# A change to a kernel

A Trainium2 kernel in raw Bass. Each change is traced through the code before it is run; then its result is given, and at the end why.

## The inputs

From the reference program:

~~~python
kernel_name = 'mk_gnn_preln_d2_gnn_r8_747c07'
~~~

The reference program's inputs, by name, type and shape:

~~~text
x: float32 [12500, 64]
src: int32 [200000]
dst: int32 [200000]
edge_attr_64: float32 [200000, 64]
L0_gnn_W_l: float32 [64, 256]
L0_gnn_b_l: float32 [256]
L0_gnn_W_r: float32 [64, 256]
L0_gnn_b_r: float32 [256]
L0_gnn_W_e: float32 [64, 256]
L0_gnn_att: float32 [4, 64]
L0_gnn_bias: float32 [64]
L0_gnn_gamma: float32 [64]
L0_gnn_beta: float32 [64]
L1_gnn_w_l: float32 [64, 64]
L1_gnn_w_r: float32 [64, 64]
L1_gnn_b: float32 [64]
~~~

## The kernel

This version passes the check below. Parts that the changes do not touch are left out, as marked.

~~~python
import numpy as np
N, E, F, H = 12500, 200000, 64, 4
NB = 98
NP = NB * 128
NT = 1563
NS = 1664
G = 128
NIT = NS // G
NHALF = NS // 16
WC = 66
MC = H * WC
AC = 329
CH = NS * 128 // 32
BIGNEG = -1.0e30
def build(nc, x, src_t, dst_t, dfirst, ea, w_l, b_l, w_r, b_r, w_e, rep, bias, v_l, v_r, cst, trow, out):
    import concourse.bass as bass
    from concourse import mybir
    f32, bf16, i32 = mybir.dt.float32, mybir.dt.bfloat16, mybir.dt.int32
    ALU, ACT, AX = mybir.AluOpType, mybir.ActivationFunctionType, mybir.AxisListType
    ds = bass.ds
    V, A, P, Q, S = nc.vector, nc.scalar, nc.tensor, nc.gpsimd, nc.sync
    def sb(name, shape, dt=f32):
        return nc.alloc_sbuf_tensor(name, shape, dt).ap()
    def dram(name, shape, dt=f32):
        return nc.dram_tensor(name, shape, dt, kind="Internal").ap()
    BIG = sb("BIG", [128, 26000 + NS * 4])
    AL = sb("AL", [128, NS * 4])
    LM = BIG[:, 26000:26000 + NS * 4]
    X0, SCR = BIG[:, 13000:13000 + NB * F], BIG[:, 19300:19300 + NB * F]
    X = AL[:, 0:NB * F]
    C = sb("C", [128, 128 + 128 + 13 + 2])
    ident, iota, sidx, padm = C[:, 0:128], C[:, 128:256], C[:, 256:269], C[:, 269:270]
    pidx = C[:, 270:271]
    Wz = sb("Wz", [128, MC])
    Wzs = sb("Wzs", [128, MC])
    Wr = sb("Wr", [65, MC])
    Wb = sb("Wb", [1, 2, MC])
    a8 = sb("a8", [128, MC])
    REP = sb("REP", [128, 256 + 192])
    W2 = sb("W2", [128, F])
    Wl2 = sb("Wl2", [128, 2, F])
    Wb5 = sb("Wb5", [5, F])
    allone = sb("allone", [128, 128])
    ones = allone[0:1, :]
    zall = sb("zall", [128, 16, 2, F])
    zo = sb("zo", [128, 2, 256])
    tmp = sb("tmp", [128, MC])
    oh = sb("oh", [128, 4, 4, 128])
    mS = sb("mS", [128, 4, 16], i32)
    mR = sb("mR", [128, 4, 16])
    alq = sb("alq", [128, 2, 64])
    lmS = sb("lmS", [128, 4, 64])
    sm = sb("sm", [128, 17, NB])
    bT = sm.rearrange("p k b -> p (k b)")[0:1, 0:NS].bitcast(i32)
    sc2 = sb("sc2", [128, 3])
    rc = sb("rc", [128, NB])
    rb = sb("rb", [128, 12, AC])
    rbf_ = rb.rearrange("p s c -> p (s c)")
    rB = rbf_[:, 0:2048].bitcast(bf16).rearrange("p (h s e) -> p h s e", h=2, e=128)
    ohT = rbf_[:, 2048:3072].rearrange("p (q s n) -> p q s n", q=2, n=128)
    hw = rbf_[:, 0:2048].rearrange("p (g h f) -> p g h f", h=4, f=F)
    PS = nc.alloc_psum_tensor("PS", [128, 8, 512], f32).ap()
    hD = dram("hD", [NP, F])
    h2D = dram("h2D", [NP, F])
    keyD = dram("keyD", [1, NS * 128 + 2])
    metaS = dram("metaS", [NHALF + 2, 128, 16], i32)
    metaR = dram("metaR", [NHALF + 2, 128, 16])
    relD = dram("relD", [NHALF + 1, 16 * 128], bf16)
    tabD = dram("tabD", [2, NS], i32)
    zD = dram("zD", [NS // 4, 128, 8 * F])
    lmD = dram("lmD", [NHALF + 2, 128, 64])
    class Tick:
        def __init__(self, name):
            self.s, self.n = nc.alloc_semaphore(name), 0
        def on(self, ins, k=1):
            ins.then_inc(self.s, k)
            self.n += k
            return ins
        def wait(self, *engines):
            for e in engines:
                e.wait_ge(self.s, self.n)
    class Flow:
        def __init__(self, name):
            self.s, self.n, self.eng = nc.alloc_semaphore(name), 0, None
        def take(self, eng, k=1):
            assert self.eng in (None, eng)
            self.eng = eng
            self.n += k
            eng.wait_ge(self.s, self.n)
        def close(self):
            if self.n:
                self.eng.wait_ge(self.s, self.n).then_inc(self.s, -self.n)
            self.n, self.eng = 0, None
    def take1(eng, sem):
        eng.wait_ge(sem, 1).then_inc(sem, -1)
    def close(*flows):
        for f in flows:
            f.close()
    sv, sa, sp, sg = Tick("sv"), Tick("sa"), Tick("sp"), Tick("sg")
    nsem = [0]
    def dsem():
        nsem[0] += 1
        return Tick(f"d{nsem[0]}")
    def dma(eng, o, i, t):
        t.on(eng.dma_start(o, i), 16)
    def v(ins):
        sv.on(ins)
        sv.wait(V)
    def barrier():
        nc.all_engine_barrier()
    def bc(ap, shape):
        return ap.to_broadcast(shape)
    dW, dC, dX, dT = dsem(), dsem(), dsem(), dsem()
    X03, X3 = (t.rearrange("p (b f) -> p b f", f=F) for t in (X0, X))
    dma(S, X03, x.rearrange("(b p) f -> p b f", p=128), dX)
    dma(A, C, cst, dC)
    dF = LM[0:1, 4800:4800 + NT].bitcast(i32)
    dma(A, dF, dfirst, dT)
    TR = LM[0:1, 0:NT]
    dma(A, TR, trow, dT)
    def by_head(t, rows):
        return t[rows, :].rearrange("p (h c) -> p h c", c=WC)
    Wz4, Wr4 = by_head(Wz, slice(0, 128)), by_head(Wr, slice(0, 65))
    a84 = by_head(a8, slice(0, 128))
    Wb4 = Wb.rearrange("p t (h c) -> p t h c", c=WC)
    dma(S, REP, rep, dW)
    dma(S, Wz4[0:64, :, 0:F], w_l.rearrange("k (h f) -> k h f", f=F), dW)
    dma(S, Wz4[64:128, :, 0:F], w_e.rearrange("k (h f) -> k h f", f=F), dW)
    dma(S, Wr4[0:64, :, 0:F], w_r.rearrange("k (h f) -> k h f", f=F), dW)
    dma(S, Wb4[:, 0, :, 0:F], b_l.rearrange("(o h f) -> o h f", o=1, f=F), dW)
    dma(S, Wb4[:, 1, :, 0:F], b_r.rearrange("(o h f) -> o h f", o=1, f=F), dW)
    dma(S, W2[0:64, :], v_l, dW)
    dma(S, W2[64:128, :], v_r, dW)
    for h in range(H):
        dma(S, Wl2[(h % 2) * 64:(h % 2) * 64 + 64, h // 2, :], w_l[:, h * F:(h + 1) * F], dW)
    dma(S, Wb5[0:4, :], b_l.rearrange("(h f) -> h f", f=F), dW)
    dma(S, Wb5[4:5, :], bias.rearrange("(o f) -> o f", o=1), dW)
    sg.on(Q.memset(allone, 1.0))
    sg.on(Q.memset(a84[:, :, 64:65], 1.0))
    sg.on(Q.memset(a84[:, :, 65:66], -1.0))
    pad = zall[0:1, 0, 0, 0:1]
    sg.on(Q.memset(pad, -5.0))
    dK = dsem()
    sg.wait(S)
    dma(S, keyD[:, 0:1], pad, dK)
    dma(S, keyD[:, NS * 128 + 1:NS * 128 + 2], pad, dK)
    TB, CMP = BIG[:, 0:2048], BIG[:, 2048:2048 + NT]
    dT.wait(V)
    dC.wait(V, P)
    prow, fbi = LM[0:1, 1600:1600 + NT], LM[0:1, 3200:3200 + NT].bitcast(i32)
    v(V.tensor_scalar(fbi, dF, 7, None, ALU.arith_shift_right))
    v(V.tensor_copy(prow, fbi))
    v(V.tensor_tensor(prow, prow, TR, ALU.add))
    v(V.memset(prow[:, 0:1], 0.0))
    sv.wait(P)
    sg.wait(P)
    for c in range(4):
        w = min(512, NT - 512 * c)
        sp.on(P.matmul(PS[:, c, 0:w], ones, prow[:, 512 * c:512 * c + w], start=True, stop=True))
    sp.wait(A)
    for c in range(4):
        w = min(512, NT - 512 * c)
        sa.on(A.copy(TB[:, 512 * c:512 * c + w], PS[:, c, 0:w]))
    sa.wait(V)
    cnt, bst, b128, eoff, bcl = (sm[:, i, 0:13] for i in range(11, 16))
    for k in range(13):
        v(V.tensor_scalar(CMP, TB[:, 0:NT], sidx[:, k:k + 1], None, ALU.is_le))
        v(V.tensor_reduce(cnt[:, k:k + 1], CMP, AX.X, ALU.add))
    v(V.tensor_scalar(cnt, cnt, -1.0, None, ALU.add))
    v(V.tensor_tensor(bst, sidx, cnt, ALU.subtract))
    v(V.tensor_scalar(b128, bst, 128.0, None, ALU.mult))
    v(V.tensor_scalar(bcl, bst, float(NB - 1), None, ALU.min))
    v(V.tensor_scalar(eoff, cnt, 128.0, None, ALU.mult))
    tI = sb("tI", [128, 3, 13], i32)
    v(V.tensor_copy(tI[:, 0, :], cnt))
    v(V.tensor_copy(tI[:, 1, :], bcl))
    v(V.tensor_copy(tI[:, 2, :], eoff))
    sv.wait(Q, S)
    dG, dB = dsem(), dsem()
    dI = AL[:, 0:NS].bitcast(i32).rearrange("p (k e) -> p k e", e=128)
    sI = AL[:, NS:2 * NS].bitcast(i32).rearrange("p (k e) -> p k e", e=128)
    for k in range(13):
        for o, t in ((dI, dst_t), (sI, src_t)):
            dG.on(Q.indirect_dma_start(o[:, k, :], None, t,
                                       bass.IndirectOffsetOnAxis(tI[:, 0, k:k + 1], 0)), 16)
    with nc.allow_non_contiguous_dma(reason="two small tables, once"):
        for r in range(2):
            dma(S, tabD[r, :].rearrange("(k p) -> p k", p=128), tI[:, 1 + r, :], dB)
    dB.wait(S)
    dG.wait(V)
    REL = BIG[:, 0:NS].rearrange("p (k e) -> p k e", e=128)
    SF = BIG[:, NS:2 * NS]
    DF = BIG[:, 2 * NS:3 * NS].rearrange("p (k e) -> p k e", e=128)
    V1, V2 = BIG[:, 3 * NS:4 * NS], BIG[:, 4 * NS:5 * NS]
    v(V.tensor_copy(SF, AL[:, NS:2 * NS].bitcast(i32)))
    v(V.tensor_copy(BIG[:, 2 * NS:3 * NS], AL[:, 0:NS].bitcast(i32)))
    for k in range(13):
        sv.on(V.tensor_scalar(REL[:, k, :], DF[:, k, :], b128[:, k:k + 1], None, ALU.subtract))
    sv.wait(V, P)
    RELf, DFf = BIG[:, 0:NS], BIG[:, 2 * NS:3 * NS]
    RB = BIG[:, 7 * NS:7 * NS + NS // 2].bitcast(bf16)
    v(V.tensor_copy(RB, RELf))
    sv.wait(S)
    dM = dsem()
    dma(S, relD[0:NHALF].rearrange("(k a) (b e) -> (a b) k e", a=8, e=128), RB.rearrange("p (k e) -> p k e", e=128), dM)
    dma(S, relD[NHALF:NHALF + 1].rearrange("a (b e) -> (a b) e", e=128), RB[0:16, 0:128], dM)
    v(V.tensor_scalar(V1, RELf, 0.0, None, ALU.is_ge))
    v(V.scalar_tensor_tensor(V2, RELf, 127.0, V1, ALU.is_le, ALU.mult))
    v(V.scalar_tensor_tensor(V1, DFf, 1.0, V2, ALU.add, ALU.mult))
    v(V.tensor_scalar(V2, V1, -1.0, None, ALU.add))
    sv.wait(S)
    dma(S, keyD[:, 1:1 + NS * 128].rearrange("o (k p e) -> (o p) k e", p=128, e=128),
        V2.rearrange("p (k e) -> p k e", e=128), dK)
    MR, MS = BIG[:, 5 * NS:6 * NS], BIG[:, 6 * NS:7 * NS].bitcast(i32)
    for which, frm, to in ((0, RELf, MR), (1, SF, MS)):
        for k in range(13):
            bk = which * 4 + k // 4
            sp.on(P.transpose(PS[:, bk, (k % 4) * 128:(k % 4) * 128 + 128], frm[:, k * 128:k * 128 + 128], ident))
        sp.wait(V)
        for q in range(4):
            w = min(512, NS - 512 * q)
            sv.on(V.tensor_copy(to[:, 512 * q:512 * q + w], PS[:, which * 4 + q, 0:w]))
    sv.wait(S)
    MR3 = MR.rearrange("p (a c) -> p a c", c=16)
    dma(S, metaR[0:NHALF].rearrange("a p c -> p a c"), MR3, dM)
    dma(S, metaR[NHALF:NHALF + 2].rearrange("a p c -> p a c"), MR3[:, 0:2, :], dM)
    MS3 = MS.rearrange("p (a c) -> p a c", c=16)
    dma(S, metaS[0:NHALF].rearrange("a p c -> p a c"), MS3, dM)
    dma(S, metaS[NHALF:NHALF + 2].rearrange("a p c -> p a c"), MS3[:, 0:2, :], dM)
    dM.wait(S)
    dK.wait(S)
    dW.wait(V, P)
    sg.wait(V)
    lin = sm[:, 5, 0:4]
    prod = tmp[:, 0:256].rearrange("p (h f) -> p h f", f=F)
    attv = REP[:, 0:256].rearrange("p (h f) -> p h f", f=F)
    def extend(w4, n):
        v(V.tensor_tensor(prod[0:n], w4[:, :, 0:F], attv[0:n], ALU.mult))
        v(V.tensor_reduce(lin[0:n], prod[0:n], AX.X, ALU.add))
        v(V.tensor_scalar(w4[:, :, 64], lin[0:n], 0.2, None, ALU.mult))
        v(V.tensor_scalar(w4[:, :, 65], lin[0:n], -0.2, None, ALU.mult))
    v(V.tensor_scalar(a84[:, :, 0:F], attv, 0.8, None, ALU.mult))
    v(V.tensor_tensor(Wb4[:, 0, :, 0:F], Wb4[:, 0, :, 0:F], Wb4[:, 1, :, 0:F], ALU.add))
    extend(Wz4, 128)
    extend(Wr4[0:64], 64)
    extend(Wb4[:, 0, :, :], 1)
    v(V.tensor_copy(Wr[64:65, :], Wb[:, 0, :]))
    v(V.tensor_copy(Wzs, Wz))
    v(V.tensor_tensor(Wzs[0:64, :], Wzs[0:64, :], Wr[0:64, :], ALU.add))
    v(V.tensor_scalar(Wl2, Wl2, 0.25, None, ALU.mult))
    v(V.tensor_scalar(Wb5[0:4, :], Wb5[0:4, :], 0.25, None, ALU.mult))
    def layernorm_relu(xin, hout, s3, t0):
        mean, var, rstd = sm[:, t0, :], sm[:, t0 + 1, :], sm[:, t0 + 2, :]
        v(V.tensor_reduce(mean, xin, AX.X, ALU.add))
        v(V.tensor_scalar(mean, mean, 1.0 / F, None, ALU.mult))
        v(V.tensor_tensor(hout, xin, bc(mean.unsqueeze(2), [128, NB, F]), ALU.subtract))
        sv.wait(A)
        sa.on(A.activation(s3, hout, ACT.Square))
        sa.wait(V)
        v(V.tensor_reduce(var, s3, AX.X, ALU.add))
        v(V.tensor_scalar(var, var, 1.0 / F, 1e-5, ALU.mult, ALU.add))
        sv.wait(A)
        sa.on(A.activation(var, var, ACT.Sqrt))
        sa.wait(V)
        v(V.reciprocal(rstd, var))
        v(V.tensor_scalar(hout, hout, 0.0, None, ALU.max))
        v(V.tensor_tensor(hout, hout, bc(rstd.unsqueeze(2), [128, NB, F]), ALU.mult))
    dX.wait(V)
    H0 = AL[:, 0:NB * F]
    H03 = H0.rearrange("p (b f) -> p b f", f=F)
    layernorm_relu(X03, H03, SCR.rearrange("p (b f) -> p b f", f=F), 8)
    sv.wait(S, P)
    dH = dsem()
    dma(S, hD.rearrange("(b p) f -> p b f", p=128), H03, dH)
    barrier()
    hT = zo.rearrange("p t c -> p (t c)")[0:65, :].rearrange("p (t c) -> p t c", c=128)
    sv.on(V.memset(hT[64:65, :, :], 1.0))
    sv.wait(P)
    at = {}
    for b in range(NB + 1):
        if b < NB:
            if b >= 2:
                P.wait_ge(sa.s, at["copy", b - 2])
            sp.on(P.transpose(PS[0:64, b % 2, 0:128], H03[:, b, :], ident))
            if b >= 4:
                A.wait_ge(sp.s, at["mul", b - 4])
            sp.wait(A)
            sa.on(A.copy(hT[0:64, b % 4, :], PS[0:64, b % 2, 0:128]))
            at["copy", b] = sa.n
        if b >= 1:
            b -= 1
            P.wait_ge(sa.s, at["copy", b])
            if b >= 4:
                P.wait_ge(sv.s, at["out", b - 4])
            sp.on(P.matmul(PS[:, 2 + b % 4, 0:MC], hT[:, b % 4, :], Wr, start=True, stop=True))
            at["mul", b] = sp.n
            sp.wait(V)
            sv.on(V.tensor_copy(BIG[:, b * MC:(b + 1) * MC], PS[:, 2 + b % 4, 0:MC]))
            at["out", b] = sv.n
    sv.wait(S)
    dma(S, bT, tabD[0:1, :], dB)
    dB.wait(S, V, P)
    dH.wait(S, Q)
    barrier()
    def sems(name, n):
        return [nc.alloc_semaphore(f"{name}{i}") for i in range(n)]
    def flows(name, n):
        return [Flow(f"{name}{i}") for i in range(n)]
    NQ = G // 4
    hs = sems("hs", 8)
    assert [q.num for q in hs] == list(range(hs[0].num, hs[0].num + 8))
    es, st, ms, mr, mb, mf = flows("es", 4), flows("st", 4), flows("ms", 4), flows("mr", 4), flows("mb", 2), flows("mf", 2)
    gf, t_rdy, zo_rdy, oh_rdy, m_rdy, dv_done, go, fin = flows("p1_", 8)
    Q.inc_swdge_sem(hs, [64] * 8, mode="add")
    for q in st:
        S.sem_inc(q.s, 16)
    S.sem_inc(mf[1].s, 1)
    S.sem_inc(dv_done.s, 4)
    def load_src(row, slot):
        S.dma_start(mS[:, slot, :], metaS[row, :, :].rearrange("a p c -> (a p) c")).then_inc(ms[slot].s, 16)
    msf = Flow("msf")
    S.sem_inc(msf.s, 2)
    for half in range(2):
        load_src(ds(half, 1), half)
    barrier()
    def load_rel_turned(row, p):
        S.dma_start(rB[:, p, :, :].rearrange("p s e -> p (s e)"),
                    relD[row, :].rearrange("a c -> (a c)").partition_broadcast(128)).then_inc(mb[p].s, 16)
    class Table:
        def __init__(self, eng, tab, i, name, top):
            self.eng, self.tab, self.i, self.top = eng, tab, i, top
            self.regs = [eng.alloc_register(f"{name}{j}") for j in range(16)]
        def __call__(self, j):
            if j % 16 == 0:
                self.eng.load(self.regs, self.tab[0:1, ds(self.i * G + j, 16)])
            return self.eng.snap(self.regs[j % 16], min_val=0, max_val=self.top)
    def ahead(eng, ap):
        eng.lower_ap(ap)
        return ap
    def load_rel(row, slot):
        S.dma_start(mR[:, slot, :], metaR[row, :, :].rearrange("a p c -> (a p) c")).then_inc(mr[slot].s, 16)
    def onehots(q):
        if q % 4 == 0:
            mrv.take(V)
        k = q % 4
        return V.tensor_tensor(oh[:, q % 4, :, :], bc(iota.unsqueeze(1), [128, 4, 128]),
                               bc(mR[:, (q // 4) % 4, 4 * k:4 * k + 4].unsqueeze(2), [128, 4, 128]), ALU.is_equal)
    def onehot(eng, q, k):
        j = 4 * (q % 4) + k
        return eng.tensor_scalar(oh[:, q % 4, k, :], iota, mR[:, (q // 4) % 4, j:j + 1], None, ALU.is_equal)
    def onehots_turned(q):
        p = (q // 4) % 2
        if q % 4 == 0:
            mb[p].take(V, 16)
        k = q % 4
        return V.tensor_scalar(ohT[:, q % 2, :, :], rB[:, p, 4 * k:4 * k + 4, :], pidx, None, ALU.is_equal)
    load_rel_turned(ds(0, 1), 0)
    for q in range(2):
        onehots_turned(q).then_inc(oh_rdy.s, 1)
    close(mb[0])
    with nc.Fori(0, NIT) as i:
        et = Table(S, tabD[1:2, :], i, "e", NT * 128 - 128)
        for j in range(G):
            if j % 16 == 12:
# ... lines 365 to 373 left out
        for j in range(G):
# ... lines 375 to 379 left out
            if j % 4 == 0:
                gf.take(Q)
            Q.indirect_dma_start(zall[:, j % 16, 0, :], None, hD,
                                 bass.IndirectOffsetOnAxis(mS[:, (j // 16) % 4, j % 16:j % 16 + 1], 0)
                                 ).then_inc(hs[q % 8], 16)
        pt = Table(P, bT, i, "pb", NB - 1)
        def turn(p):
            for j in (2 * p, 2 * p + 1):
                if j % 16 == 0:
                    take1(P, go.s)
                if j % 4 == 0:
                    P.wait_ge(hs[(j // 4) % 8], 64)
                    es[(j // 4) % 4].take(P, 64)
                ins = P.transpose(PS[:, p % 2, (j % 2) * 128:(j % 2) * 128 + 128],
                                  zall[:, j % 16, :, :].rearrange("p t f -> p (t f)"), ident)
            ins.then_inc(t_rdy.s, 1)
        def products(j):
            xr = ahead(P, BIG[:, ds(pt(j) * MC, MC)])
            if j % 4 == 0:
                oh_rdy.take(P)
            dv_done.take(P)
            if j % 2 == 0:
                zo_rdy.take(P)
            m = PS[:, 2 + j % 4, 0:MC]
            P.matmul(m, zo[:, (j // 2) % 2, (j % 2) * 128:(j % 2) * 128 + 128], Wz, start=True, stop=False)
            P.matmul(m, ohT[:, (j // 4) % 2, j % 4, :], xr, start=False, stop=True).then_inc(m_rdy.s, 1)
        turn(0)
        for p in range(G // 2):
# ... lines 408 to 411 left out
        for p in range(G // 2):
            t_rdy.take(A)
            A.copy(zo[:, p % 2, :], PS[:, p % 2, 0:256]).then_inc(zo_rdy.s, 1)
            if p % 2 == 1:
                q = p // 2
# ... lines 417 to 419 left out
        def keep_alpha(half):
            V.tensor_copy(AL[:, ds(i * (4 * G) + 64 * half, 64)], alq[:, half % 2, :])
        for j in range(G):
            m_rdy.take(V)
# ... lines 424 to 429 left out
            for h in range(H):
                m = PS[:, 2 + j % 4, h * WC:(h + 1) * WC]
                k = V.scalar_tensor_tensor(m, m, 0.0, a84[:, h, :], ALU.max, ALU.mult,
                                           accum_out=alq[:, (j // 16) % 2, 4 * (j % 16) + h:4 * (j % 16) + h + 1])
            k.then_inc(dv_done.s, 1)
            if j % 16 == 15:
# ... lines 436 to 441 left out
    for q in st:
        S.wait_ge(q.s, 16)
    D, Fl, AT = BIG[:, 0:CH + 2], BIG[:, 6660:6660 + CH + 1], BIG[:, 13320:13320 + CH]
    dD = dsem()
    kf = keyD[0, :]
    for h in range(4):
# ... lines 448 to 452 left out
    def move(q, o, i):
        if q % 2:
            sa.on(A.copy(o, i))
        else:
            sv.on(V.tensor_copy(o, i))
# ... lines 458 to 472 left out
    B = D[:, 0:CH]
# ... lines 474 to 477 left out
        def d(ap):
            return ap[:, ::-1] if backwards else ap
# ... lines 480 to 504 left out
    FWD = LM
# ... lines 506 to 517 left out
    for q in range(26):
        frm, to = (AT, AL4) if q < 13 else (B, LM4)
# ... lines 520 to 524 left out
        for r in range(4):
            c = 4 * k + r
            sp.on(P.transpose(PS[:, q % 4, r * 128:r * 128 + 128], frm[:, c * 128:c * 128 + 128], ident))
        sp.wait(A if q % 2 else V)
        move(q, to[:, 4 * k:4 * k + 4, :, :], PS[:, q % 4, :].rearrange("p (c j h) -> p c j h", c=4, h=4))
        marks.append((sv.n, sa.n))
    sv.wait(S)
    sa.wait(S)
    dL = dsem()
    LM3 = LM.rearrange("p (a c) -> p a c", c=64)
    dma(S, lmD[0:NHALF].rearrange("a p c -> p a c"), LM3, dL)
    dma(S, lmD[NHALF:NHALF + 2].rearrange("a p c -> p a c"), LM3[:, 0:2, :], dL)
# ... lines 537 to 539 left out
    sa.wait(V)
    sg.on(Q.memset(rb[:, :, 264:265], 1.0))
    sg.on(Q.memset(BIG[:, 16000:26000], 0.0))
    sg.wait(P)
    v(V.memset(BIG[:, 0:16000], 0.0))
    dL.wait(V, S)
    v(V.memset(BIG[:, 26000:32300], 0.0))
    hb = zall.rearrange("p (q s) t f -> p q s t f", s=4)
    hq, ml = flows("hq", 4), flows("ml", 4)
    o2_rdy, hx, hz, x_rdy, px_rdy, ag_rdy, rbf, hbf, c2_acc, lm_st, mrf, mrv, mrq = flows("p2_", 13)
    def load_maxima(row, slot):
        S.dma_start(lmS[:, slot, :], lmD[row, :, :].rearrange("a p c -> (a p) c")).then_inc(ml[slot].s, 16)
# ... lines 552 to 568 left out
    with nc.Fori(0, NIT) as i:
# ... lines 570 to 583 left out
        for q in range(NQ):
            k = q % 4
            alq4 = ahead(A, AL[:, ds(i * (4 * G) + 16 * q, 16)].rearrange("p (s h) -> p s h", h=4))
            rbf.take(A, {0: 2, 2: 0}.get(q, 1))
            r = rb[:, 4 * (q % 3):4 * (q % 3) + 4, :]
            A.copy(r[:, :, 256:260], alq4).then_inc(hx.s, 1)
            if k == 0:
                ml[(q // 4) % 4].take(A, 16)
            A.copy(r[:, :, 260:264], lmS[:, (q // 4) % 4, 16 * k:16 * k + 16].rearrange("p (s h) -> p s h", h=4)
                   ).then_inc(lm_st.s, 1)
            hq[k].take(A, 16)
            A.copy(r[:, :, 265:329], hb[:, k, :, 1, :]).then_inc(hz.s, 1)
            lm_st.take(A)
            for n in range(4):
                ins = A.activation(r[:, n, 192:256], hb[:, k, n, 0, :], ACT.Copy, scale=r[:, n, 259:260])
            ins.then_inc(x_rdy.s, 1)
        for q in range(NQ):
# ... lines 601 to 606 left out
            Q.tensor_tensor(r[:, :, 0:192].rearrange("p s (h f) -> p s h f", f=F),
                            bc(hb[:, q % 4, :, 0, :].unsqueeze(2), [128, 4, 3, F]),
                            bc(r[:, :, 256:259].unsqueeze(3), [128, 4, 3, F]), ALU.mult).then_inc(px_rdy.s, 1)
        for j in range(G):
            if j % 4 == 0:
# ... lines 612 to 615 left out
            P.matmul(PS[:, j % 8, 0:AC], oh[:, (j // 4) % 4, j % 4, :], rb[:, 4 * ((j // 4) % 3) + j % 4, :],
                     start=True, stop=True).then_inc(ag_rdy.s, 1)
        vt = Table(V, bT, i, "wb", NB - 1)
        for j in range(G):
            a = ahead(V, BIG[:, ds(vt(j) * AC, AC)])
            if j % 4 == 3:
                ag_rdy.take(V)
# ... lines 623 to 625 left out
            else:
                c2_acc.take(V)
                ag_rdy.take(V)
            V.tensor_tensor(a, a, PS[:, j % 8, 0:AC], ALU.add).then_inc(c2_acc.s, 1)
            if j % 16 == 9:
                mrv.take(V)
# ... lines 632 to 637 left out
        S.wait_ge(ml[half].s, 16)
    S.sem_inc(mrv.s, 1)
    barrier()
    ACC = BIG[:, 0:NB * AC].rearrange("p (b c) -> p b c", c=AC)
    es3 = ACC[:, :, 265:329]
    den, Mx, ct = ACC[:, :, 256:260], ACC[:, :, 260:264], ACC[:, :, 264]
    SM = sm
    ac1 = SM[:, 1, :]
    def sm4(k):
        return SM[:, k:k + 4, :].rearrange("p k b -> p (k b)").rearrange("p (b h) -> p b h", h=4)
    as4, w4 = sm4(2), sm4(6)
    v(V.tensor_scalar(rc, ct, 1.0, None, ALU.max))
    v(V.reciprocal(rc, rc))
    v(V.tensor_scalar(ac1, ct, 1.0, -1.0, ALU.min, ALU.add))
    v(V.tensor_scalar(ac1, ac1, -BIGNEG, None, ALU.mult))
    v(V.tensor_tensor(Mx, Mx, bc(ac1.unsqueeze(2), [128, NB, 4]), ALU.add))
    GB = 7
    NG = NB // GB
    zg = AL[:, 0:2 * GB * 128].rearrange("p (t g c) -> p t g c", t=2, c=128)
    hDv = hD.rearrange("(b p) f -> p b f", p=128)
    dZ = [dsem(), dsem()]
    z4 = zo.rearrange("p t (u c) -> p (t u) c", c=128)
    at = {}
    def self_loop_inputs(g):
        t, bs = g % 2, slice(g * GB, (g + 1) * GB)
        if g >= 2:
            S.wait_ge(sp.s, at["turn", (g - 1) * GB - 1])
            V.wait_ge(sp.s, at["turn", (g - 1) * GB - 1])
        dma(S, zg[:, t, :, 0:F], hDv[:, bs, :], dZ[t])
        sv.on(V.tensor_tensor(zg[:, t, :, F:128], es3[:, bs, :], bc(rc[:, bs].unsqueeze(2), [128, GB, F]), ALU.mult))
        at["in", g] = sv.n, dZ[t].n
    sp.on(P.matmul(PS[:, 7, 0:MC], ones, Wb[:, 0, :], start=True, stop=True))
    sp.wait(V)
    v(V.tensor_copy(tmp, PS[:, 7, 0:MC]))
    self_loop_inputs(0)
    for b in range(NB + 1):
        if b < NB:
            g, u = b // GB, b % GB
            if u == 0:
                if g + 1 < NG:
                    self_loop_inputs(g + 1)
                P.wait_ge(sv.s, at["in", g][0])
                P.wait_ge(dZ[g % 2].s, at["in", g][1])
            if b >= 2:
                P.wait_ge(sa.s, at["copy", b - 2])
            sp.on(P.transpose(PS[:, b % 2, 0:128], zg[:, g % 2, u, :], ident))
            at["turn", b] = sp.n
            if b >= 4:
                A.wait_ge(sp.s, at["mul", b - 4])
            sp.wait(A)
            sa.on(A.copy(z4[:, b % 4, :], PS[:, b % 2, 0:128]))
            at["copy", b] = sa.n
        if b >= 1:
            b -= 1
            m = PS[:, 2 + b % 6, 0:MC]
            if b >= 6:
                P.wait_ge(sv.s, at["sum", b - 6])
            P.wait_ge(sa.s, at["copy", b])
            sp.on(P.matmul(m, z4[:, b % 4, :], Wzs, start=True, stop=True))
            at["mul", b] = sp.n
            sp.wait(V)
            v(V.tensor_tensor(m, m, tmp, ALU.add))
            for h in range(H):
                w = slice(h * WC, (h + 1) * WC)
                k = V.scalar_tensor_tensor(m[:, w], m[:, w], 0.0, a84[:, h, :], ALU.max, ALU.mult,
                                           accum_out=as4[:, b, h:h + 1])
            sv.on(k)
            at["sum", b] = sv.n
    sv.wait(V)
    v(V.tensor_tensor(w4, Mx, as4, ALU.max))
    v(V.tensor_tensor(Mx, Mx, w4, ALU.subtract))
    v(V.tensor_tensor(as4, as4, w4, ALU.subtract))
    sv.wait(A)
    sa.on(A.activation(Mx, Mx, ACT.Exp))
    sa.on(A.activation(as4, as4, ACT.Exp))
    sa.wait(V)
    v(V.tensor_tensor(den, den, Mx, ALU.mult))
    v(V.tensor_tensor(den, den, as4, ALU.add))
    v(V.tensor_scalar(w4, den, 1e-16, None, ALU.add))
    v(V.reciprocal(w4, w4))
    v(V.tensor_tensor(Mx, Mx, w4, ALU.mult))
    v(V.tensor_tensor(as4, as4, w4, ALU.mult))
    v(V.tensor_tensor(den, den, w4, ALU.mult))
    ow = sm4(10)
    v(V.tensor_copy(ow, Mx))
# ... lines 723 to 725 left out
    at = {}
    def own_inputs(g):
        t = g % 2
        if g >= 2:
            S.wait_ge(sg.s, at["own", (g - 1) * GB - 1])
        dma(S, zg[:, t, :, 0:F], hDv[:, g * GB:(g + 1) * GB, :], dZ[t])
        at["in", g] = dZ[t].n
# ... lines 733 to 735 left out
    for b in range(NB + 3):
        if b < NB:
# ... lines 738 to 742 left out
            if b >= 8:
                Q.wait_ge(sv.s, at["agg", b - 8])
            sg.on(Q.tensor_tensor(hw[:, b % 8], bc(zg[:, g % 2, u, 0:F].unsqueeze(1), [128, 4, F]),
                                  bc(as4[:, b, :].unsqueeze(2), [128, 4, F]), ALU.mult))
            at["own", b] = sg.n
            a = ACC[:, b, 0:256]
            a4 = a.rearrange("p (h f) -> p h f", f=F)
            v(V.tensor_tensor(a4, a4, bc(ow[:, b, :].unsqueeze(2), [128, H, F]), ALU.mult))
            V.wait_ge(sg.s, at["own", b])
            sv.on(V.tensor_tensor(a, a, hw[:, b % 8].rearrange("p h f -> p (h f)"), ALU.add))
            at["agg", b] = sv.n
            k = b % 2
            if b >= 2:
                P.wait_ge(sa.s, at["copy", b - 2])
            P.wait_ge(sv.s, at["agg", b])
            P.transpose(PS[:, k, 0:128], ACC[:, b, 0:128], ident)
            P.transpose(PS[:, k, 128:256], ACC[:, b, 128:256], ident)
            sp.on(P.transpose(PS[0:5, k, 256:384], ACC[:, b, 256:261], ident))
            at["turn", b] = sp.n
            if b >= 4:
                A.wait_ge(sp.s, at["mul", b - 4])
            A.wait_ge(sp.s, at["turn", b])
            A.copy(aT[:, b % 4, :], PS[:, k, 0:256])
            sa.on(A.copy(a5[:, b % 4, :], PS[0:5, k, 256:384]))
            at["copy", b] = sa.n
        if 1 <= b <= NB:
            c = b - 1
            k, y = c % 4, PS[:, 2 + c % 6, 0:F]
            P.wait_ge(sa.s, at["copy", c])
            if c >= 6:
                P.wait_ge(sv.s, at["out", c - 6])
            P.matmul(y, aT[:, k, 0:128], Wl2[:, 0, :], start=True, stop=False)
            P.matmul(y, aT[:, k, 128:256], Wl2[:, 1, :], start=False, stop=False)
            sp.on(P.matmul(y, a5[:, k, :], Wb5, start=False, stop=True))
            at["mul", c] = sp.n
        if b >= 3:
            c = b - 3
            V.wait_ge(sp.s, at["mul", c])
            sv.on(V.tensor_copy(Y3[:, c, :], PS[:, 2 + c % 6, 0:F]))
            at["out", c] = sv.n
    sv.wait(V)
    sa.wait(V)
    barrier()
    dma(S, X3, x.rearrange("(b p) f -> p b f", p=128), dX)
    YC3, SQ3, Z2 = ACC[:, :, 64:128], ACC[:, :, 128:192], ACC[:, :, 192:320]
    gam, bet, b1 = REP[:, 256:320], REP[:, 320:384], REP[:, 384:448]
    part, mu, sc = rb[:, 0, 0:F], rb[:, 1, 0:F], rb[:, 2, 0:F]
    def total(t3, to, scale):
        v(V.tensor_reduce(part, t3.rearrange("p b f -> p f b"), AX.X, ALU.add))
        sv.wait(P)
        sp.on(P.matmul(PS[:, 0, 0:F], allone, part, start=True, stop=True))
        sp.wait(V)
        v(V.tensor_scalar(to, PS[:, 0, 0:F], scale, None, ALU.mult))
    def whole(ap):
        return bc(ap.unsqueeze(1), [128, NB, F])
    v(V.tensor_scalar(Y3[:, NB - 1, :], Y3[:, NB - 1, :], padm, None, ALU.mult))
    total(Y3, mu, 1.0 / N)
    v(V.tensor_tensor(YC3, Y3, whole(mu), ALU.subtract))
    v(V.tensor_scalar(YC3[:, NB - 1, :], YC3[:, NB - 1, :], padm, None, ALU.mult))
    sv.wait(A)
    sa.on(A.activation(SQ3, YC3, ACT.Square))
    sa.wait(V)
    total(SQ3, sc, 1.0 / N)
    v(V.tensor_scalar(sc, sc, 1e-5, None, ALU.add))
    sv.wait(A)
    sa.on(A.activation(sc, sc, ACT.Sqrt))
    sa.wait(V)
    v(V.reciprocal(sc, sc))
    v(V.tensor_tensor(sc, sc, gam, ALU.mult))
    v(V.tensor_tensor(YC3, YC3, whole(sc), ALU.mult))
    v(V.tensor_tensor(YC3, YC3, whole(bet), ALU.add))
    v(V.tensor_scalar(YC3, YC3, 0.0, None, ALU.max))
    dX.wait(V)
    v(V.tensor_tensor(X3, X3, YC3, ALU.add))
    layernorm_relu(X3, YC3, SQ3, 8)
# ... lines 818 to 827 left out
    Q.inc_swdge_sem(g1, [64] * 8, mode="add")
# ... lines 829 to 832 left out
    with nc.Fori(0, NIT) as i:
# ... lines 834 to 851 left out
        for j in range(G):
# ... lines 853 to 857 left out
            P.matmul(PS[:, j % 8, 0:F], oh[:, (j // 4) % 4, j % 4, :], zall[:, j % 16, 0, :],
                     start=True, stop=True).then_inc(a3_rdy.s, 1)
        vt = Table(V, bT, i, "ub", NB - 1)
        onehots(0).then_inc(o3_rdy.s, 1)
        for j in range(G):
# ... lines 863 to 866 left out
            c3_acc.take(V)
            V.tensor_tensor(a, a, PS[:, j % 8, 0:F], ALU.add).then_inc(c3_acc.s, 1)
            if j % 4 == 3:
                V.sem_inc(gf.s, 1)
# ... lines 871 to 880 left out
    at = {}
    dO = dsem()
    outv = out.rearrange("(b p) f -> p b f", p=128)
    for b in range(NB + 1):
        if b < NB:
            if b >= 2:
                P.wait_ge(sa.s, at["copy", b - 2])
            sp.on(P.transpose(PS[:, b % 2, 0:128], Z2[:, b, :], ident))
            if b >= 4:
                A.wait_ge(sp.s, at["mul", b - 4])
            sp.wait(A)
            sa.on(A.copy(z4[:, b % 4, :], PS[:, b % 2, 0:128]))
            at["copy", b] = sa.n
        if b >= 1:
            b -= 1
            P.wait_ge(sa.s, at["copy", b])
            if b >= 6:
                P.wait_ge(sv.s, at["out", b - 6])
# ... lines 899 to 907 left out
def kernel(**inputs):
# ... lines 909 to 914 left out
    arrays = {
# ... lines 916 to 922 left out
        "rep": np.tile(np.concatenate([a["L0_gnn_att"].reshape(-1), a["L0_gnn_gamma"], a["L0_gnn_beta"],
# ... lines 924 to 928 left out
    arrays["cst"] = np.concatenate([np.eye(128), np.tile(p[None, :], (128, 1)), p[:, None] + 128 * np.arange(13)[None, :],
# ... lines 930 to 933 left out
    aps = [nc.dram_tensor(k, t.shape, mybir.dt.from_np(t.dtype), kind="ExternalInput").ap() for k, t in arrays.items()]
    out = nc.dram_tensor("out", (NP, F), mybir.dt.float32, kind="ExternalOutput").ap()
# ... lines 936 to 939 left out
~~~

## The check

Each version is built for the chip and then run in the instruction-level simulator with its race detector on. The run must end, and the outputs must be finite and agree with the reference within bounds. A version can fail by a data race, a semaphore race, a deadlock, NaN or inf, wrong values, a read of memory that it has not written, or a refusal by the build. The simulator fills memory that was never written with NaN and refuses most reads of bytes that still belong to an earlier tile.

## Change 1, to the kernel above

~~~diff
--- before.py
+++ after.py
@@ -26,15 +26,17 @@
     BIG = sb("BIG", [128, 26000 + NS * 4])
     AL = sb("AL", [128, NS * 4])
     LM = BIG[:, 26000:26000 + NS * 4]
-    X0, SCR = BIG[:, 13000:13000 + NB * F], BIG[:, 19300:19300 + NB * F]
+    X0, SCR = BIG[:, 0:NB * F], BIG[:, NB * F:2 * NB * F]
+    def tab(k):
+        return BIG[:, 12544 + k * NS:12544 + (k + 1) * NS]
     X = AL[:, 0:NB * F]
     C = sb("C", [128, 128 + 128 + 13 + 2])
     ident, iota, sidx, padm = C[:, 0:128], C[:, 128:256], C[:, 256:269], C[:, 269:270]
     pidx = C[:, 270:271]
     Wz = sb("Wz", [128, MC])
     Wzs = sb("Wzs", [128, MC])
-    Wr = sb("Wr", [65, MC])
-    Wb = sb("Wb", [1, 2, MC])
+    Wr = sb("Wr", [128, 2, MC])
+    Wb = BIG[0:1, 32070:32070 + 2 * MC].rearrange("p (t c) -> p t c", c=MC)
     a8 = sb("a8", [128, MC])
     REP = sb("REP", [128, 256 + 192])
     W2 = sb("W2", [128, F])
@@ -112,21 +114,26 @@
         return ap.to_broadcast(shape)
     dW, dC, dX, dT = dsem(), dsem(), dsem(), dsem()
     X03, X3 = (t.rearrange("p (b f) -> p b f", f=F) for t in (X0, X))
+    dF = tab(7)[0:1, 0:NT].bitcast(i32)
+    dma(A, dF, dfirst, dT)
+    TR = tab(8)[0:1, 0:NT]
+    dma(S, TR, trow, dT)
+    dma(A, C, cst, dC)
+    dT.wait(S)
     dma(S, X03, x.rearrange("(b p) f -> p b f", p=128), dX)
-    dma(A, C, cst, dC)
-    dF = LM[0:1, 4800:4800 + NT].bitcast(i32)
-    dma(A, dF, dfirst, dT)
-    TR = LM[0:1, 0:NT]
-    dma(A, TR, trow, dT)
     def by_head(t, rows):
         return t[rows, :].rearrange("p (h c) -> p h c", c=WC)
-    Wz4, Wr4 = by_head(Wz, slice(0, 128)), by_head(Wr, slice(0, 65))
+    Wz4 = by_head(Wz, slice(0, 128))
+    Wr4 = Wr.rearrange("p t (h c) -> p t h c", c=WC)
     a84 = by_head(a8, slice(0, 128))
     Wb4 = Wb.rearrange("p t (h c) -> p t h c", c=WC)
     dma(S, REP, rep, dW)
     dma(S, Wz4[0:64, :, 0:F], w_l.rearrange("k (h f) -> k h f", f=F), dW)
     dma(S, Wz4[64:128, :, 0:F], w_e.rearrange("k (h f) -> k h f", f=F), dW)
-    dma(S, Wr4[0:64, :, 0:F], w_r.rearrange("k (h f) -> k h f", f=F), dW)
+    sg.on(Q.memset(Wr, 0.0))
+    sg.wait(S)
+    for t in range(2):
+        dma(S, Wr4[64 * t:64 * t + 64, t, :, 0:F], w_r.rearrange("k (h f) -> k h f", f=F), dW)
     dma(S, Wb4[:, 0, :, 0:F], b_l.rearrange("(o h f) -> o h f", o=1, f=F), dW)
     dma(S, Wb4[:, 1, :, 0:F], b_r.rearrange("(o h f) -> o h f", o=1, f=F), dW)
     dma(S, W2[0:64, :], v_l, dW)
@@ -136,6 +143,8 @@
     dma(S, Wb5[0:4, :], b_l.rearrange("(h f) -> h f", f=F), dW)
     dma(S, Wb5[4:5, :], bias.rearrange("(o f) -> o f", o=1), dW)
     sg.on(Q.memset(allone, 1.0))
+    ONE = tab(1)[:, 0:NT]
+    sg.on(Q.memset(ONE, 1.0))
     sg.on(Q.memset(a84[:, :, 64:65], 1.0))
     sg.on(Q.memset(a84[:, :, 65:66], -1.0))
     pad = zall[0:1, 0, 0, 0:1]
@@ -144,10 +153,10 @@
     sg.wait(S)
     dma(S, keyD[:, 0:1], pad, dK)
     dma(S, keyD[:, NS * 128 + 1:NS * 128 + 2], pad, dK)
-    TB, CMP = BIG[:, 0:2048], BIG[:, 2048:2048 + NT]
+    TB, CMP = tab(0), tab(6)[:, 0:NT]
     dT.wait(V)
     dC.wait(V, P)
-    prow, fbi = LM[0:1, 1600:1600 + NT], LM[0:1, 3200:3200 + NT].bitcast(i32)
+    prow, fbi = tab(9)[0:1, 0:NT], tab(10)[0:1, 0:NT].bitcast(i32)
     v(V.tensor_scalar(fbi, dF, 7, None, ALU.arith_shift_right))
     v(V.tensor_copy(prow, fbi))
     v(V.tensor_tensor(prow, prow, TR, ALU.add))
@@ -162,10 +171,10 @@
         w = min(512, NT - 512 * c)
         sa.on(A.copy(TB[:, 512 * c:512 * c + w], PS[:, c, 0:w]))
     sa.wait(V)
+    sg.wait(V)
     cnt, bst, b128, eoff, bcl = (sm[:, i, 0:13] for i in range(11, 16))
     for k in range(13):
-        v(V.tensor_scalar(CMP, TB[:, 0:NT], sidx[:, k:k + 1], None, ALU.is_le))
-        v(V.tensor_reduce(cnt[:, k:k + 1], CMP, AX.X, ALU.add))
+        v(V.scalar_tensor_tensor(CMP, TB[:, 0:NT], sidx[:, k:k + 1], ONE, ALU.is_le, ALU.mult, accum_out=cnt[:, k:k + 1]))
     v(V.tensor_scalar(cnt, cnt, -1.0, None, ALU.add))
     v(V.tensor_tensor(bst, sidx, cnt, ALU.subtract))
     v(V.tensor_scalar(b128, bst, 128.0, None, ALU.mult))
@@ -177,8 +186,8 @@
     v(V.tensor_copy(tI[:, 2, :], eoff))
     sv.wait(Q, S)
     dG, dB = dsem(), dsem()
-    dI = AL[:, 0:NS].bitcast(i32).rearrange("p (k e) -> p k e", e=128)
-    sI = AL[:, NS:2 * NS].bitcast(i32).rearrange("p (k e) -> p k e", e=128)
+    dI = tab(2).bitcast(i32).rearrange("p (k e) -> p k e", e=128)
+    sI = tab(3).bitcast(i32).rearrange("p (k e) -> p k e", e=128)
     for k in range(13):
         for o, t in ((dI, dst_t), (sI, src_t)):
             dG.on(Q.indirect_dma_start(o[:, k, :], None, t,
@@ -187,18 +196,37 @@
         for r in range(2):
             dma(S, tabD[r, :].rearrange("(k p) -> p k", p=128), tI[:, 1 + r, :], dB)
     dB.wait(S)
+    def layernorm_relu(xin, hout, s3, t0):
+        mean, var, rstd = sm[:, t0, :], sm[:, t0 + 1, :], sm[:, t0 + 2, :]
+        v(V.tensor_reduce(mean, xin, AX.X, ALU.add))
+        v(V.tensor_scalar(mean, mean, 1.0 / F, None, ALU.mult))
+        v(V.tensor_tensor(hout, xin, bc(mean.unsqueeze(2), [128, NB, F]), ALU.subtract))
+        sv.wait(A)
+        sa.on(A.activation(s3, hout, ACT.Square))
+        sa.wait(V)
+        v(V.tensor_reduce(var, s3, AX.X, ALU.add))
+        v(V.tensor_scalar(var, var, 1.0 / F, 1e-5, ALU.mult, ALU.add))
+        sv.wait(A)
+        sa.on(A.activation(var, var, ACT.Sqrt))
+        sa.wait(V)
+        v(V.reciprocal(rstd, var))
+        v(V.scalar_tensor_tensor(hout, hout, 0.0, bc(rstd.unsqueeze(2), [128, NB, F]), ALU.max, ALU.mult))
+    dX.wait(V)
+    H0 = AL[:, 0:NB * F]
+    H03 = H0.rearrange("p (b f) -> p b f", f=F)
+    layernorm_relu(X03, H03, SCR.rearrange("p (b f) -> p b f", f=F), 8)
+    sv.wait(S)
+    dH = dsem()
+    dma(S, hD.rearrange("(b p) f -> p b f", p=128), H03, dH)
     dG.wait(V)
-    REL = BIG[:, 0:NS].rearrange("p (k e) -> p k e", e=128)
-    SF = BIG[:, NS:2 * NS]
-    DF = BIG[:, 2 * NS:3 * NS].rearrange("p (k e) -> p k e", e=128)
-    V1, V2 = BIG[:, 3 * NS:4 * NS], BIG[:, 4 * NS:5 * NS]
-    v(V.tensor_copy(SF, AL[:, NS:2 * NS].bitcast(i32)))
-    v(V.tensor_copy(BIG[:, 2 * NS:3 * NS], AL[:, 0:NS].bitcast(i32)))
+    RELf, SF, DFf, V1, V2 = tab(4), tab(5), tab(6), tab(7), tab(8)
+    REL, DF = (t.rearrange("p (k e) -> p k e", e=128) for t in (RELf, DFf))
+    v(V.tensor_copy(SF, tab(3).bitcast(i32)))
+    v(V.tensor_copy(DFf, tab(2).bitcast(i32)))
     for k in range(13):
         sv.on(V.tensor_scalar(REL[:, k, :], DF[:, k, :], b128[:, k:k + 1], None, ALU.subtract))
     sv.wait(V, P)
-    RELf, DFf = BIG[:, 0:NS], BIG[:, 2 * NS:3 * NS]
-    RB = BIG[:, 7 * NS:7 * NS + NS // 2].bitcast(bf16)
+    RB = BIG[:, 31200:31200 + NS // 2].bitcast(bf16)
     v(V.tensor_copy(RB, RELf))
     sv.wait(S)
     dM = dsem()
@@ -211,7 +239,7 @@
     sv.wait(S)
     dma(S, keyD[:, 1:1 + NS * 128].rearrange("o (k p e) -> (o p) k e", p=128, e=128),
         V2.rearrange("p (k e) -> p k e", e=128), dK)
-    MR, MS = BIG[:, 5 * NS:6 * NS], BIG[:, 6 * NS:7 * NS].bitcast(i32)
+    MR, MS = tab(9), tab(10).bitcast(i32)
     for which, frm, to in ((0, RELf, MR), (1, SF, MS)):
         for k in range(13):
             bk = which * 4 + k // 4
@@ -227,79 +255,60 @@
     MS3 = MS.rearrange("p (a c) -> p a c", c=16)
     dma(S, metaS[0:NHALF].rearrange("a p c -> p a c"), MS3, dM)
     dma(S, metaS[NHALF:NHALF + 2].rearrange("a p c -> p a c"), MS3[:, 0:2, :], dM)
-    dM.wait(S)
-    dK.wait(S)
     dW.wait(V, P)
     sg.wait(V)
     lin = sm[:, 5, 0:4]
     prod = tmp[:, 0:256].rearrange("p (h f) -> p h f", f=F)
     attv = REP[:, 0:256].rearrange("p (h f) -> p h f", f=F)
     def extend(w4, n):
-        v(V.tensor_tensor(prod[0:n], w4[:, :, 0:F], attv[0:n], ALU.mult))
-        v(V.tensor_reduce(lin[0:n], prod[0:n], AX.X, ALU.add))
-        v(V.tensor_scalar(w4[:, :, 64], lin[0:n], 0.2, None, ALU.mult))
-        v(V.tensor_scalar(w4[:, :, 65], lin[0:n], -0.2, None, ALU.mult))
+        v(V.tensor_tensor(prod[n], w4[:, :, 0:F], attv[n], ALU.mult))
+        v(V.tensor_reduce(lin[n], prod[n], AX.X, ALU.add))
+        v(V.tensor_scalar(w4[:, :, 64], lin[n], 0.2, None, ALU.mult))
+        v(V.tensor_scalar(w4[:, :, 65], lin[n], -0.2, None, ALU.mult))
     v(V.tensor_scalar(a84[:, :, 0:F], attv, 0.8, None, ALU.mult))
     v(V.tensor_tensor(Wb4[:, 0, :, 0:F], Wb4[:, 0, :, 0:F], Wb4[:, 1, :, 0:F], ALU.add))
-    extend(Wz4, 128)
-    extend(Wr4[0:64], 64)
-    extend(Wb4[:, 0, :, :], 1)
-    v(V.tensor_copy(Wr[64:65, :], Wb[:, 0, :]))
+    extend(Wz4, slice(0, 128))
+    for t in range(2):
+        extend(Wr4[64 * t:64 * t + 64, t], slice(64 * t, 64 * t + 64))
+    extend(Wb4[:, 0, :, :], slice(0, 1))
     v(V.tensor_copy(Wzs, Wz))
-    v(V.tensor_tensor(Wzs[0:64, :], Wzs[0:64, :], Wr[0:64, :], ALU.add))
+    v(V.tensor_tensor(Wzs[0:64, :], Wzs[0:64, :], Wr[0:64, 0, :], ALU.add))
     v(V.tensor_scalar(Wl2, Wl2, 0.25, None, ALU.mult))
     v(V.tensor_scalar(Wb5[0:4, :], Wb5[0:4, :], 0.25, None, ALU.mult))
-    def layernorm_relu(xin, hout, s3, t0):
-        mean, var, rstd = sm[:, t0, :], sm[:, t0 + 1, :], sm[:, t0 + 2, :]
-        v(V.tensor_reduce(mean, xin, AX.X, ALU.add))
-        v(V.tensor_scalar(mean, mean, 1.0 / F, None, ALU.mult))
-        v(V.tensor_tensor(hout, xin, bc(mean.unsqueeze(2), [128, NB, F]), ALU.subtract))
-        sv.wait(A)
-        sa.on(A.activation(s3, hout, ACT.Square))
-        sa.wait(V)
-        v(V.tensor_reduce(var, s3, AX.X, ALU.add))
-        v(V.tensor_scalar(var, var, 1.0 / F, 1e-5, ALU.mult, ALU.add))
-        sv.wait(A)
-        sa.on(A.activation(var, var, ACT.Sqrt))
-        sa.wait(V)
-        v(V.reciprocal(rstd, var))
-        v(V.tensor_scalar(hout, hout, 0.0, None, ALU.max))
-        v(V.tensor_tensor(hout, hout, bc(rstd.unsqueeze(2), [128, NB, F]), ALU.mult))
-    dX.wait(V)
-    H0 = AL[:, 0:NB * F]
-    H03 = H0.rearrange("p (b f) -> p b f", f=F)
-    layernorm_relu(X03, H03, SCR.rearrange("p (b f) -> p b f", f=F), 8)
-    sv.wait(S, P)
-    dH = dsem()
-    dma(S, hD.rearrange("(b p) f -> p b f", p=128), H03, dH)
     barrier()
-    hT = zo.rearrange("p t c -> p (t c)")[0:65, :].rearrange("p (t c) -> p t c", c=128)
-    sv.on(V.memset(hT[64:65, :, :], 1.0))
+    sp.on(P.matmul(PS[:, 0, 0:MC], ones, Wb[:, 0, :], start=True, stop=True))
+    sp.wait(V)
+    v(V.tensor_copy(tmp, PS[:, 0, 0:MC]))
     sv.wait(P)
+    z4 = zo.rearrange("p t (u c) -> p (t u) c", c=128)
     at = {}
-    for b in range(NB + 1):
-        if b < NB:
-            if b >= 2:
-                P.wait_ge(sa.s, at["copy", b - 2])
-            sp.on(P.transpose(PS[0:64, b % 2, 0:128], H03[:, b, :], ident))
-            if b >= 4:
-                A.wait_ge(sp.s, at["mul", b - 4])
+    for p in range(NB // 2 + 1):
+        if p < NB // 2:
+            if p >= 2:
+                P.wait_ge(sa.s, at["copy", p - 2])
+            sp.on(P.transpose(PS[:, p % 2, 0:128], H0[:, 128 * p:128 * p + 128], ident))
+            if p >= 4:
+                A.wait_ge(sp.s, at["mul", 2 * p - 7])
             sp.wait(A)
-            sa.on(A.copy(hT[0:64, b % 4, :], PS[0:64, b % 2, 0:128]))
-            at["copy", b] = sa.n
-        if b >= 1:
-            b -= 1
-            P.wait_ge(sa.s, at["copy", b])
-            if b >= 4:
-                P.wait_ge(sv.s, at["out", b - 4])
-            sp.on(P.matmul(PS[:, 2 + b % 4, 0:MC], hT[:, b % 4, :], Wr, start=True, stop=True))
-            at["mul", b] = sp.n
-            sp.wait(V)
-            sv.on(V.tensor_copy(BIG[:, b * MC:(b + 1) * MC], PS[:, 2 + b % 4, 0:MC]))
-            at["out", b] = sv.n
+            sa.on(A.copy(z4[:, p % 4, :], PS[:, p % 2, 0:128]))
+            at["copy", p] = sa.n
+        if p >= 1:
+            p -= 1
+            P.wait_ge(sa.s, at["copy", p])
+            for b in (2 * p, 2 * p + 1):
+                if b >= 6:
+                    P.wait_ge(sv.s, at["out", b - 6])
+                m = PS[:, 2 + b % 6, 0:MC]
+                sp.on(P.matmul(m, z4[:, p % 4, :], Wr[:, b % 2, :], start=True, stop=True))
+                at["mul", b] = sp.n
+                sp.wait(V)
+                sv.on(V.tensor_tensor(BIG[:, b * MC:(b + 1) * MC], m, tmp, ALU.add))
+                at["out", b] = sv.n
     sv.wait(S)
     dma(S, bT, tabD[0:1, :], dB)
     dB.wait(S, V, P)
+    dM.wait(S)
+    dK.wait(S)
     dH.wait(S, Q)
     barrier()
     def sems(name, n):
@@ -656,7 +665,6 @@
     zg = AL[:, 0:2 * GB * 128].rearrange("p (t g c) -> p t g c", t=2, c=128)
     hDv = hD.rearrange("(b p) f -> p b f", p=128)
     dZ = [dsem(), dsem()]
-    z4 = zo.rearrange("p t (u c) -> p (t u) c", c=128)
     at = {}
     def self_loop_inputs(g):
         t, bs = g % 2, slice(g * GB, (g + 1) * GB)
@@ -666,9 +674,6 @@
         dma(S, zg[:, t, :, 0:F], hDv[:, bs, :], dZ[t])
         sv.on(V.tensor_tensor(zg[:, t, :, F:128], es3[:, bs, :], bc(rc[:, bs].unsqueeze(2), [128, GB, F]), ALU.mult))
         at["in", g] = sv.n, dZ[t].n
-    sp.on(P.matmul(PS[:, 7, 0:MC], ones, Wb[:, 0, :], start=True, stop=True))
-    sp.wait(V)
-    v(V.tensor_copy(tmp, PS[:, 7, 0:MC]))
     self_loop_inputs(0)
     for b in range(NB + 1):
         if b < NB:
~~~

### Trace

**Step 1. Diff, hunk by hunk.**
- `X0`, `SCR` become BIG 0:6272 and 6272:12544; `tab(k)` is BIG from 12544 + 1664k.
- `Wr` is [128, 2, 264]; `Wb` becomes BIG[0:1, 32070:32598].
- Input DMAs: `dF` in tab(7), `TR` in tab(8), a `dT.wait(S)`, then x.
- Wr: GpSimd memset, `sg.wait(S)`, two w_r loads. ONE is memset in tab(1).
- `TB`/`CMP` are tab(0)/tab(6); `prow`/`fbi` are tab(9)/tab(10). The count uses `accum_out`.
- `dI`/`sI` are tab(2)/tab(3).
- `layernorm_relu` moves ahead of `dG.wait(V)`, with max and mult fused.
- REL, SF, DF, V1, V2 are tab(4) to tab(8); RB is BIG 31200:32032; MR/MS are tab(9)/tab(10).
- `dM.wait(S)` and `dK.wait(S)` move from before the first barrier to after the projection loop.
- `extend` takes a slice; the bias row goes; `tmp` holds the broadcast bias.
- The projection works on block pairs, banks 0-1 and 2-7. The later `z4` and `tmp` code goes.

**Step 2. Addresses.** tab(0) 12544:14208, tab(1) :15872, tab(2) :17536, tab(3) :19200, tab(4) :20864, tab(5) :22528, tab(6) :24192, tab(7) :25856, tab(8) 25856:27520, tab(9) :29184, tab(10) :30848. RB ends at 32032, Wb starts at 32070 and ends at 32598; BIG has 26000 + 6656 = 32656. All are in range and disjoint. SBUF: Wr grows by 1056 bytes and Wb frees 2112, so space shrinks.

**Step 3. Loads at the start.** dT rises to 32 from two DMAs, and both `dT.wait(S)` and `dT.wait(V)` ask for the full 32, so neither passes on partial completion. The memset of Wr is the first sg tick; `sg.wait(S)` holds the w_r loads behind it. Partitions 0:64 of t=0 and 64:128 of t=1 receive w_r; the other halves stay 0.

**Step 4. The count.** Does VectorE read ONE before its memset ends? `sg.wait(V)` stands before the loop over k. The instruction gives (TB <= sidx) * 1, summed into `cnt[:, k:k+1]`, the same accumulator form that the edge loop uses with `a84`. TB is written for columns 0:1563, and 1563 are read. The counts are unchanged.

**Step 5. The gathers beside the layernorm.** The indirect DMAs write tab(2) and tab(3), from 15872 to 19200. The layernorm touches BIG 0:12544, AL 0:6272 and sm rows 8, 9, 10. `b128` is sm row 13 and `cnt` row 11, so nothing is lost. `dX.wait(V)` covers x. ScalarE's Square and Sqrt are bracketed by `sv.wait(A)` and `sa.wait(V)`. The fused last op computes max(h, 0) * rstd, as before. The H0 store follows `sv.wait(S)`; AL is only read in the projection, and `dH.wait(S, Q)` comes after it.

**Step 6. Reuse of the tabs.** DF falls on CMP, V1 on dF, V2 on TR, MR on prow, MS on fbi. prow was read by TensorE, whose results reached VectorE through `sp.wait(A)` and `sa.wait(V)`. The others had VectorE readers, or for CMP only a VectorE write, finished through `v`, whose `sv.wait(V)` follows each op. No old reader is left open.

**Step 7. Weights and bias.** `Wr4[64:128, 1]` has shape [64, 4, 66], and `prod`, `attv` and `lin` take partitions 64:128, so both SBUF inputs start in the same quadrant. `extend` on Wb fills columns 64 and 65, so `Wb[:, 0, :]` is wholly written before the matmul with `ones` (K = 1). `tmp` was scratch for `prod`; the copy from bank 0 comes after the last extend. The printed lines do not overwrite tmp before the self-loop phase; the omitted ones are not judged.

**Step 8. Projection, first trips.** p=0: transpose of H0[:, 0:128] to bank 0, after `sv.wait(P)` has covered the tmp copy out of bank 0. Rows 0:64 are block 0 features, rows 64:128 block 1. Next trip: matmuls b=0 and b=1 with Wr[:, 0] and Wr[:, 1], banks 2 and 3; the zero halves remove the wrong block. VectorE adds tmp, with one PSUM input, and writes BIG 0:264 and 264:528.

Middle, p=4: ScalarE reuses z4 slot 0, last read by matmuls 0 and 1, and waits for `at["mul", 1]` = 2*4-7. b=6 reuses bank 2 after `at["out", 0]`. Bank 0 at p=2 follows `at["copy", 0]`. Each PSUM bank is therefore handed over through a semaphore.

Last: the pair p=48 gives b=96 and 97. Block 97 writes BIG 25608:25872.

**Step 9. Which readers of BIG below 25872 can still be running?** TensorE's transposes of tab(4) and tab(5) ended before `sp.wait(V)`. The RB, MR and MS stores start at 31200, 27520 and 29184, above the output, so the delayed `dM.wait(S)` does no harm to them. Remaining is the key store:

`dma(S, keyD[:, 1:1 + NS * 128]..., V2.rearrange(...), dK)`

V2 is tab(8), from 25856. Block 97 ends at 25872. The overlap is 25856:25872, 16 fp32 columns, or 64 bytes, on all 128 partitions. They are k=0, e=0..15 of V2, which the store reads.

**Step 10. Does any line order that read before the write?** Formerly `dK.wait(S)` preceded the barrier ahead of the projection. It now follows the whole loop. Before the loop come `dW.wait(V, P)`, on a different semaphore, and `barrier()`, which no printed line ties to DMA completion. Inside the loop VectorE waits only for sp. The sync engine's later `sv.wait(S)` orders VectorE before S, not the DMA before VectorE. dW's DMAs were issued before the key store, so their completion says nothing of it; the Trainium skill's DMA page also states that completion is not FIFO per issuing engine and that the ordering available is the completion semaphore. The read and the write are unordered.

The roughly 850 KB store will probably finish long before block 97, so values would likely be right; the happens-before edge is still absent.

**Step 11. Remaining places.** `dB.wait(S, V, P)` still follows the bT load. The pad value in zall is covered by dK before the edge loop. `z4` is defined before its later use.

**Step 12. Weighing.** Addresses, zero halves, bias and bank hand-overs close. One fault stays open: VectorE's write of block 97 against the key DMA's read of the first 16 columns of V2, with `dK.wait(S)` too late. It is missing from the ordering on every schedule, so a race detector should report it ahead of any value error. The forecast is a data race; the doubt is whether the detector flags accesses that are far apart in time.

Verdict before the run: it fails with a data race (chance of passing: 12 in 100).

### Result

The version failed with a data race.

~~~text
RaceCondition: Single-core race (core 0)
WRITE(BIG) without proper synchronization with prior op READ(BIG) that updates d5 to 48, but this WRITE only waited on d5 >= 0. The prior op is SDMA packets on HWDGE queue of SP (qSPDynamicHW) engines 0,1,2,3,4,5,6,7,8,9,10,11,12,13,14,15 (#24 on engine 0).
Prior Instruction I-285 :  SP DMACopy wait:S[sv]>=52 out=[dt.float32@keyD_set+1:[[128, 128], [16384, 13], [1, 128]]] in=[dt.float32@BIG_set+25856:[[32656, 128], [128, 13], [1, 128]]] queue=qSPDynamicHW mode=Copy oob_is_err=True cce_op=AluOpType.bypass single_packet=False ant_dge_precooked=True  update:S[d5]+=16
Current Instruction I-1063 : DVE TensorTensor wait:S[sp]>=178 out=[dt.float32@BIG_set+25608:[[32656, 128], [1, 264]]] in=[dt.float32@PS_set+1536:[[4096, 128], [1, 264]], dt.float32@tmp_set:[[264, 128], [1, 264]]] op=AluOpType.add  update:S[sv]++1
~~~

## Trying a fix

Steps 9 and 10 found this fault. I-285 is the key store reading V2 from 25856, third DMA on `dK` (d5 to 48). I-1063 is block 97's add into 25608:25872. Moving every tab up 16 columns separates them and keeps the late `dK.wait(S)`.

~~~diff
--- before.py
+++ after.py
@@ -29,5 +29,5 @@
     X0, SCR = BIG[:, 0:NB * F], BIG[:, NB * F:2 * NB * F]
     def tab(k):
-        return BIG[:, 12544 + k * NS:12544 + (k + 1) * NS]
+        return BIG[:, 12560 + k * NS:12560 + (k + 1) * NS]
     X = AL[:, 0:NB * F]
     C = sb("C", [128, 128 + 128 + 13 + 2])
~~~

tab(8) now starts at 12560 + 8 * 1664 = 25872, exactly where block 97 ends, so the store and the projection share no byte. tab(10) ends at 30864, below RB at 31200, and tab(0) stays above SCR. All uses of the tabs move together, and the meta stores stay above the output. The remaining risk is a second fault that the early stop hid, in later phases or left-out lines; the trace's other hand-overs make that unlikely. Chance of passing: 88 in 100.

The patched version passed the check.

The run confirms that moving the tabs up 16 columns closes the race and that no second fault was hidden behind it; the patched version was not run on a chip. It cures the fault, since the store and block 97 share no byte, and adds no wait. It gives up only 16 of the 352 free columns between `tab(10)` and `RB`. Another place to mend is a `dK.wait(V)` before block 97's add.

## Why change 1 failed

The rule comes from the Trainium skill's DMA page: only the full completion increment shows that a DMA is done with its bytes. In the passing kernel V2 also lay under the projection output (6656:8320), but `dK.wait(S)` and the `barrier()` after it held the projection back.

On a chip the read is equally unordered, and an overtaken store would put projection values into the keys. The store was issued long before block 97, so it would likely have finished; not run.

The trace in hindsight. Steps 9 and 10 decided it, and both hold: the columns shared by V2 and block 97, and the `dK.wait(S)` that now follows the loop.

Step 12's doubt, whether the detector flags accesses that lie far apart in time, is settled: it does. Step 10's estimate that the store would finish first is a guess about timing, which no run shows. Step 7 left the omitted lines unjudged for `tmp`. The trace named no second fault, and the patched version passed with no other line changed.

To carry over. When a DMA completion wait is moved past a loop so that stores can overlap it, compare the whole range of bytes that the loop writes with the range of every source that those stores still read. Where two ranges overlap, order the completion wait before the write that reaches the shared bytes, or move the ranges apart, as the patch did here.
